# A change to a kernel

A Trainium2 kernel in raw Bass. Each change is traced through the code before it is run; then its result is given, and at the end why.

## The inputs

From the reference program:

~~~python
kernel_name = 'mk_metaformer_d1_conv_nhwc256_r2_303303'
~~~

The reference program's inputs, by name, type and shape:

~~~text
x: float32 [1, 64, 128, 128]
L0_conv_ln_w: float32 [64, 128, 128]
L0_conv_ln_b: float32 [64, 128, 128]
L0_conv_wq: float32 [128, 64]
L0_conv_wk: float32 [128, 64]
L0_conv_wv: float32 [128, 64]
L0_conv_wb: float32 [4, 64]
L0_conv_wg_w: float32 [128, 64]
L0_conv_wg_b: float32 [128]
L0_conv_wrep_w: float32 [64, 128]
L0_conv_wrep_b: float32 [64]
L0_ffn_Wg: float32 [128, 8]
L0_ffn_bg: float32 [8]
L0_ffn_W1: float32 [8, 128, 512]
L0_ffn_b1: float32 [8, 512]
L0_ffn_W2: float32 [8, 512, 128]
L0_ffn_b2: float32 [8, 128]
~~~

## The kernel

This version passes the check below. Parts that the changes do not touch are left out, as marked.

~~~python
from contextlib import ExitStack
import concourse.bass as bass
from concourse import mybir
P = 128
F32 = mybir.dt.float32
F32R = mybir.dt.float32r
F16 = mybir.dt.float16
I32 = mybir.dt.int32
ALU = mybir.AluOpType
ACT = mybir.ActivationFunctionType
AX_X = mybir.AxisListType.X
RSQRT_SEED = float(0x5F3759DF)
BIG = 3.0e38
class Chain:
    def __init__(self, engine, sem):
        self.engine, self.sem, self.count = engine, sem, 0
    def link(self, instruction):
        self.count += 1
        instruction.then_inc(self.sem, 1)
        self.engine.wait_ge(self.sem, self.count)
def wait(engine, sem, value):
# ... lines 22 to 35 stand in the diff
    HC = wq.shape[0]
    D = HC // NH
    HALF = H // 2
    R = 4
    UNITS = H // R
    NQ = R * W
    ROWSTATS = 6
    CH = 4
    CR = HALF // CH
    E, _, HID = W1.shape
    HB = HID // P
    TOKENS = C * H
    TILE = 256
    BATCHES = ((0, 16), (16, 12), (28, 12), (40, 24))
    TABLE_OF = (0, 0, 0, 1)
    PART_ROWS = (40, 24)
    PART_TILES = [2 * n * P // TILE + E - 1 for n in PART_ROWS]
    TILES = sum(PART_TILES)
    REGION = [n * P + TILE for n in PART_ROWS]
    ROW = W + 2
    PADS = 2 * E - 1
    RANK_AT = 2 * NH * (D + 1)
    IN_BUFS = 8
    YO_BUFS = 4
    B2_ROWS = 33
    assert W == P and H == P and 2 * C == P and HC == P and UNITS % 2 == 0
    with ExitStack() as ctx:
# ... lines 63 to 68 left out
        xt = sb("xt", [P, HALF, W])
        shared = sb("shared", [P, HALF, W])
# ... lines 71 to 78 left out
        rstd = sb("rstd", [P, HALF])
        tmp_a = sb("tmp_a", [P, HALF])
        tmp_b = sb("tmp_b", [P, HALF])
# ... lines 82 to 84 left out
        rstd2 = sb("rstd2", [P, HALF])
# ... lines 86 to 88 left out
        ebits = sb("ebits", [P, 4], I32)
        ebits2 = sb("ebits2", [P, 4], I32)
# ... lines 91 to 108 left out
        tiles_i = sb("tiles_i", [P, E], I32)
        tiles_f = [sb(f"tiles_f{k}", [P, E]) for k in range(4)]
        token_id = sb("token_id", [P, HALF])
# ... lines 112 to 115 left out
        w_at = sb("w_at", [1, TILES], I32)
        b1_at = sb("b1_at", [1, TILES], I32)
        row_at = sb("row_at", [1, TILES], I32)
        count_at = sb("count_at", [1, 2 * E], I32)
        delta = sb("delta", [1, E])
        blank = sb("blank", [P, 2, W + 1])
        pad_place = sb("pad_place", [P, 2 * PADS, 2], I32)
        region_base = [sb(f"region_base{k}", [P, E]) for k in range(2)]
        carry = [sb(f"carry{k}", [P, E]) for k in range(len(BATCHES) + 2)]
# ... lines 125 to 133 left out
        tiles_j = sb("tiles_j", [P, E], I32)
        x1_memory = ExitStack()
        x1 = x1_memory.enter_context(nc.sbuf_tensor("x1", [P, HALF, W], F32))
# ... lines 137 to 140 left out
        bias_rows = bias_memory.enter_context(nc.sbuf_tensor("bias_rows", [2 * NH, HALF * W], F32))
        bias_memory.close()
        pay = [sb("pay0", [P, PART_ROWS[0], ROW])]
        most = max(n for _, n in BATCHES)
# ... lines 145 to 147 left out
        oh = [sb(f"oh{k}", [P, most, E]) for k in range(2)]
        oh_sum = sb("oh_sum", [P, most + 1, E], F16)
        top = [sb(f"top{k}", [P, most]) for k in range(2)]
        key = sb("key", [P, most])
        gate_e = sb("gate_e", [P, most])
        weight = [sb(f"weight{k}", [P, HALF]) for k in range(2)]
        posf = sb("posf", [P, most])
        pos = [sb(f"pos{k}", [P, HALF], I32) for k in range(2)]
# ... lines 156 to 172 left out
        dve_square_junk = L[1][:].rearrange("p h i k -> p (h i k)")[:, 0:CR * W // 2]
        square_junk = L[0][:].rearrange("p h i k -> p (h i k)")[:, 0:CR * W // 2]
# ... lines 175 to 178 left out
        turned = sba("turned", [P, 1])
# ... lines 180 to 185 left out
        before, bg_f = gt[0][:, 0, :], gt[0][:, 1, :]
# ... lines 187 to 189 left out
        pay += [sbm(f"pay{k}", [P, PART_ROWS[1], ROW]) for k in (1, 2)]
# ... lines 191 to 198 left out
        row_place = [r.bitcast(I32) for r in rows_in]
        routed = [nc.dram_tensor(f"routed{k}", [E * REGION[k] + (E - 1) * TILE, ROW], F32, kind="Internal").ap() for k in range(2)]
        expert_out = nc.dram_tensor("expert_out", [2 * TOKENS + 2 * PADS * TILE, W], F32, kind="Internal").ap()
# ... lines 202 to 261 left out
        rows_scaled = sem("rows_scaled")
# ... lines 263 to 266 left out
        lg_ready = sem("lg_ready")
        gap_ready = sem("gap_ready")
        gate_exp = sem("gate_exp")
        picks_ready = sem("picks_ready")
        ranks_full = sem("ranks_full")
        ranks_read = sem("ranks_read")
        meta_ready = sem("meta_ready")
        copied = sem("copied")
        scattered = [[sem(f"scattered{b}_{k}") for k in range(2)] for b in range(len(BATCHES))]
# ... lines 276 to 298 left out
        def chunk(c):
            return slice(c * CR, (c + 1) * CR)
        TAIL_ROWS = (HALF - 36) // CH
        def tail(c):
            return slice(36 + c * TAIL_ROWS, 36 + (c + 1) * TAIL_ROWS)
        def tail_slot(c, k):
            return slice((2 * c + k) * TAIL_ROWS, (2 * c + k + 1) * TAIL_ROWS)
# ... lines 306 to 314 left out
        def rows(u, p):
            if isinstance(u, int):
                return slice((u // 2) * R, (u // 2) * R + R)
# ... lines 318 to 321 left out
        BODY_ROWS = 12
# ... lines 323 to 333 left out
                e = step(s, s % BODY, e)
                if extra and (s - LOOPS[1]) % 2:
                    extra((s - LOOPS[1]) // BODY, (s - LOOPS[1]) % BODY // 2)
            for s in range(LOOPS[2], TILES + 2):
                e = step(s, s % BODY, e)
        def tile_stages(s):
            if not isinstance(s, int):
                return True, True, True, True
            return s + 1 < TILES, 0 <= s < TILES, 1 <= s <= TILES, s >= 2
        def tile_at(t):
            return slice(t, t + 1) if isinstance(t, int) else bass.ds(t, 1)
        def sent_count(b, t):
            return 32 * ((t - b) // YO_BUFS + 1) if t >= b else 0
        def expert_of(engine, table, t, step):
            return engine.value_load(table[0:1, tile_at(t)], min_val=0, max_val=(E - 1) * step)
        GROUPS = HALF // R
        def plan():
            stats, scale, rows_at, turns, gates, picks, ranks, second = ({} for _ in range(8))
            for g in range(GROUPS - 1):
                stats[2 * g + 5] = g
            for b, (first, n) in enumerate(BATCHES[:3]):
                m, c = n // R, 2 * ((first + n) // R - 1) + 5
                scale[c] = b
                for q in range(m):
# ... lines 358 to 367 stand in the diff
        def scatter_plan():
            open_, second_at, at = [], {}, {}
            waiting = [[b, k, 0, rank_step[b] + 1 if k == 0 else None] for b in range(3) for k in range(2)]
            for s in range(LAST):
                at[s] = []
                quota = 5 if s < UNITS else 8
                for item in waiting:
                    b, k, done, start = item
                    while start is not None and start <= s and item[2] < BATCHES[b][1] and len(at[s]) < quota:
                        at[s].append((b, k, item[2]))
                        item[2] += 1
                    if k == 0 and item[2] == BATCHES[b][1] and waiting[2 * b + 1][3] is None:
                        second_at.setdefault(min(s + 2, LAST - 1), []).append(b)
                        waiting[2 * b + 1][3] = min(s + 2, LAST - 1) + 1
            rest = [(b, k, i) for b, k, done, _ in waiting for i in range(done, BATCHES[b][1])]
            return at, second_at, rest
        scatters_at, second_at, scatters_left = scatter_plan()
        assert sorted(b for bs in second_at.values() for b in bs) == [0, 1, 2]
        def meta_count(b, k):
            order = sorted([(rank_step[c], 0, c) for c in range(3)] + [(s, 1, c) for s in second_at for c in second_at[s]])
            return order.index(next(o for o in order if o[1] == k and o[2] == b)) + 1
        def part_row(b, i):
            return BATCHES[b][0] + i - (PART_ROWS[0] if TABLE_OF[b] else 0)
        def row_statistics(first, stop):
# ... lines 392 to 398 stand in the diff
            chain.link(nc.vector.tensor_scalar(mean[:, k], mean[:, k], 0.5, None, ALU.mult))
            chain.link(nc.vector.tensor_tensor(tmp_a[:, k], me, mo, ALU.subtract))
            chain.link(nc.vector.scalar_tensor_tensor(tmp_a[:, k], tmp_a[:, k], 0.25, tmp_a[:, k], ALU.mult, ALU.mult))
# ... lines 402 to 407 stand in the diff
            chain.link(nc.vector.tensor_scalar(bits2, bits, -125.0, None, ALU.add))
            chain.link(nc.vector.tensor_scalar(bits, bits2, 1, None, ALU.arith_shift_right))
            chain.link(nc.vector.tensor_scalar(bits2, bits, -1.0, 141.0, ALU.mult, ALU.add))
            chain.link(nc.vector.tensor_scalar(scale.bitcast(I32), bits2, 23, None, ALU.arith_shift_left))
        @block.sync
        def _(sp):
            for c in range(CH):
                for f in range(2):
                    sp.dma_start(xt[f * C:(f + 1) * C, chunk(c), :], xv[f, :, chunk(c), :]).then_inc(x_in[c], 16)
                if c == 0:
                    for n, w in enumerate((wq, wk, wv, wg_w)):
                        for f in range(2):
                            sp.dma_start(wraw[:, n, f, :], w).then_inc(w_in, 16)
            for f in range(2):
                sp.dma_start(brep[f * C:(f + 1) * C, :], wrep_b.rearrange("(c o) -> c o", o=1)).then_inc(w_in, 16)
            sp.dma_start(wrep_raw, wrep_w).then_inc(w_in, 16)
            sp.dma_start(bgrow[:], wg_b.rearrange("(o c) -> o c", o=1)).then_inc(w_in, 16)
            for n in range(2):
                sp.wait_ge(bias_copied, (n + 1) * HALF // R // 2)
                some = slice(n * HALF // 2, (n + 1) * HALF // 2)
                for f in range(2):
                    for h in range(NH):
                        sp.dma_start(biasN[f * C + some.start:f * C + some.stop, h, :],
                                     bias_rows[f * NH + h:f * NH + h + 1, :].rearrange(
# ... lines 432 to 446 left out
            def pad_rows(k, at, n):
                where = routed[k][at].rearrange("(k p) w -> p k w", p=P)
                sp.dma_start(where[:, :, 0:W + 1], blank[:]).then_inc(padded[k], 16)
                sp.dma_start(where[:, :, W + 1:W + 2], pad_place[:, k * PADS + n, :].bitcast(F32).unsqueeze(2),
                             allow_slow_non_contiguous=True).then_inc(padded[k], 16)
            for k in range(2):
                for n in range(E - 1):
                    pad_rows(k, slice(E * REGION[k] + n * TILE, E * REGION[k] + (n + 1) * TILE), E + n)
            def pad_regions(k):
                sp.wait_ge(counts_ready, k + 1)
                for e in range(E):
                    at = sp.value_load(count_at[0:1, k * E + e:k * E + e + 1], min_val=0, max_val=PART_ROWS[k] * P)
                    pad_rows(k, bass.ds(at + e * REGION[k], TILE), e)
# ... lines 460 to 463 left out
            def load_rows(t):
                k = int(t >= PART_TILES[0])
                wait(sp, y_sent[t % YO_BUFS], sent_count(t % YO_BUFS, t - IN_BUFS))
                at = sp.value_load(row_at[0:1, t:t + 1], min_val=0, max_val=E * REGION[k] + (E - 2) * TILE)
                sp.dma_start(rows_in[t % IN_BUFS], routed[k][bass.ds(at, TILE)].rearrange("(k p) w -> p k w", p=P)
# ... lines 469 to 472 left out
            for b in range(3):
                for k in range(2):
                    sp.wait_ge(scattered[b][k], 16 * BATCHES[b][1])
# ... lines 476 to 482 left out
            for k in range(2):
                sp.wait_ge(scattered[3][k], 16 * BATCHES[3][1])
# ... lines 485 to 488 left out
            for g in range(3):
                if g == 2:
                    sp.wait_ge(y0_added, 4)
                for k in range(2):
                    for f in range(2):
                        slot = slice((2 * (g % 2) + k) * BODY_ROWS, (2 * (g % 2) + k + 1) * BODY_ROWS)
# ... lines 495 to 498 left out
            for g in range(3):
                sp.wait_ge(y0_added, 4 * g + 4)
                some = slice(g * BODY_ROWS, (g + 1) * BODY_ROWS)
# ... lines 502 to 514 left out
        def _(pool):
# ... lines 516 to 534 left out
            for f in range(2):
                chain.link(nc.gpsimd.iota(token_id[f * C:(f + 1) * C, :], [[1, HALF]], base=f * HALF,
# ... lines 537 to 548 left out
            def copy_x1(u, p):
                if p == 0:
                    wait(pool, xs_ready, u)
                    nc.gpsimd.tensor_copy(xf[:].rearrange("p (r w) -> p r w", w=W), x1[:, rows(u, 0), :]).then_inc(xf_ready, 1)
            def low_x(u, p):
                hi = slice(p * C, (p + 1) * C)
                lo = slice((1 - p) * C, (2 - p) * C)
                pool.wait_ge(xs_high, u + 1)
                wait(pool, og_ready, 2 * (u - 2))
                nc.gpsimd.tensor_tensor(xs[p][lo], xf[hi], xs[p][hi], ALU.subtract).then_inc(xs_ready, 1)
            def gate(u, p, half):
# ... lines 560 to 563 left out
                k = slice(2 * half, 2 * half + 2)
                nc.gpsimd.tensor_tensor(og[p][:, k, :], gt[p][:, k, :], on[half][:], ALU.mult).then_inc(og_part, 1)
                pool.wait_ge(og_part, 2 * u + half + 1)
                nc.gpsimd.tensor_tensor(og[p][:, k, :], og[p][:, k, :], on[half][:], ALU.add).then_inc(og_ready, 1)
            def normal_rows(g):
                pool.wait_ge(rows_scaled, sum(1 for c in scale_at if c < {g_: t for t, g_ in rows_at.items()}[g]))
                for i in range(g * R, (g + 1) * R):
                    last = nc.gpsimd.tensor_scalar(pay[0][:, i, 0:W], xt[:, i, :], mean[:, i:i + 1], rstd[:, i:i + 1],
                                                   ALU.subtract, ALU.mult)
                last.then_inc(xn_ready, 1)
            def scatter_rows(b, k, i):
                pool.wait_ge(meta_ready, meta_count(b, k) if b < 3 else 7)
                source = pay[0] if b < 3 else pay[1 + k]
                row = BATCHES[b][0] + i
                pool.indirect_dma_start(routed[TABLE_OF[b]], bass.IndirectOffsetOnAxis(ap=pos[k][:, row:row + 1], axis=0),
                                        source[:, part_row(b, i), :], None).then_inc(scattered[b][k], 16)
            def step(s, p):
# ... lines 581 to 583 left out
                if p == 1 and s < UNITS:
                    for b in range(3):
                        for k in range(2):
                            wait(pool, scattered[b][k], 16 * sum((b, k) == at[:2] for t in range(s) for at in scatters_at[t]))
# ... lines 588 to 599 left out
            def send_rows(t):
# ... lines 601 to 603 left out
                for k in range(2):
                    pool.indirect_dma_start(
                        expert_out,
                        bass.IndirectOffsetOnAxis(ap=row_place[t % IN_BUFS][:, k, W + 1:W + 2], axis=0),
                        yo[t % YO_BUFS][:, k, :], None).then_inc(y_sent[t % YO_BUFS], 16)
            late = [(3, k, i) for k in range(2) for i in range(BATCHES[3][1])]
            begin, spread = 3, PART_TILES[0] - 12
            for t in range(TILES):
                u = max(t - begin, 0)
                for b, k, i in late[min(len(late), len(late) * u // spread):min(len(late), len(late) * max(t + 1 - begin, 0) // spread)]:
# ... lines 614 to 618 left out
        def _(act):
# ... lines 620 to 638 left out
            for c in range(CH):
                act.wait_ge(x1_ready, c + 1)
                for k in range(2 if c < CH // 2 else 0):
                    last = nc.scalar.activation(square_junk.rearrange("p (r w) -> p r w", w=W),
# ... lines 643 to 651 left out
            def high_x(u, p):
                act.wait_ge(xf_ready, (u - p) // 2 + 1)
                wait(act, vg_full, 2 * (u - 1))
                hi = slice(p * C, (p + 1) * C)
# ... lines 656 to 675 left out
                    last = nc.scalar.activation(L[p][:, h, i, :], L[p][:, h, i, :], ACT.Exp, scale=-1.0,
                                                bias=lmin[p][:, h * R + i:h * R + i + 1])
                last.then_inc(exp_done, 1)
            def copy_og(u, p):
                act.wait_ge(ogt_full, u + 1)
                wait(act, oproj_done, u)
                nc.scalar.activation(ogT[:], B[:], ACT.Copy).then_inc(ogt_ready, 1)
            def copy_turned(g, bank):
                act.wait_ge(xn_T, g + 1)
                wait(act, lg_full, g)
                nc.scalar.activation(xnT[:], bank, ACT.Copy).then_inc(xnT_ready, 1)
            def gate_exponential(b):
                act.wait_ge(gap_ready, b + 1)
                nc.scalar.activation(gate_e[:, 0:BATCHES[b][1]], key[:, 0:BATCHES[b][1]], ACT.Exp).then_inc(gate_exp, 1)
            def weight_squares(n):
                raw = w_raw[n][:].rearrange("p a r w -> p (a r w)")
                last = nc.scalar.activation(w_h[n][:].rearrange("p b e d -> p (b e d)"), raw, ACT.Square,
                                            accum_out=wsq[:, n:n + 1])
                if n == 0:
                    chain.link(last)
                else:
                    last.then_inc(wsq_ready, 1)
            def step(s, p):
                unit(s, p, 2, exponentials, 3)
                unit(s, p, 1, gate_and_high_v, 0)
                unit(s, p, 2, high_p, 0)
                unit(s, p, 0, high_x)
                unit(s, p, 2, high_p, 1)
                if s in ranks_at:
                    gate_exponential(ranks_at[s])
                unit(s, p, 1, gate_and_high_v, 1)
                unit(s, p, 3, copy_og)
                if s - 1 in turns_at:
                    copy_turned(turns_at[s - 1], PT[0][:])
                unit(s, p, 1, exponentials, 0)
                unit(s, p, 0, copy_qk, 0)
                unit(s, p, 1, exponentials, 1)
                unit(s, p, 0, copy_qk, 1)
                unit(s, p, 2, high_p, 2)
                unit(s, p, 2, high_p, 3)
                unit(s, p, 1, exponentials, 2)
                if s == UNITS:
                    act.wait_ge(ffn_in, 2 * HB * 16)
                    act.wait_ge(xf_ready, UNITS // 2)
                    weight_squares(0)
                if s == UNITS + 1:
                    weight_squares(1)
            attention_steps(step)
            act.wait_ge(hscale_ready, 1)
            for n in range(2):
                nc.scalar.activation(w_h[n][:].rearrange("p b e d -> p (b e d)"), w_raw[n][:].rearrange("p a r w -> p (a r w)"),
                                     ACT.Copy, scale=hscale[:, n:n + 1]).then_inc(w_high, 1)
            for g in range(10, GROUPS):
                copy_turned(g, PT[g % 2][:])
            def tile_step(s, m, _=None):
                tokens, first, second, weighting = tile_stages(s)
                q = m % 2
                if tokens:
                    t, p = s + 1, 1 - q
                    act.wait_ge(fxT_full, t + 1)
                    nc.scalar.activation(fx_h[p][:], AB[p][:, 0:TILE], ACT.Copy).then_inc(fx_high, 1)
                if first:
                    t, p = s, q
                    e = expert_of(act, b1_at, s, HB)
                    for pair in range(2):
                        act.wait_ge(h_full, 2 * t + pair + 1)
                        for k in range(2):
                            b = 2 * pair + k
# ... lines 744 to 746 left out
                if weighting:
# ... lines 748 to 750 left out
                    for k in range(2):
                        last = nc.scalar.activation(yo[b][:, k, :], PT[p][:, k * P:(k + 1) * P], ACT.Copy,
                                                    scale=rows_in[(m - 2) % IN_BUFS][:, k, W:W + 1])
                    last.then_inc(y_ready, 1)
                if isinstance(s, int) and s == 1:
                    gate_exponential(3)
                    act.wait_ge(xn_ready, GROUPS)
                    nc.scalar.activation(pay[2][:, :, 0:W], pay[1][:, :, 0:W], ACT.Copy).then_inc(copied, 1)
# ... lines 759 to 764 left out
        def _(dve):
            chain = Chain(dve, dve_step)
            for c in range(CH):
# ... lines 768 to 771 left out
                if loaded:
                    chain.link(last)
                    row_scales(chain, slice(loaded[0] * CR, (loaded[-1] + 1) * CR), 1e-6)
                k = chunk(c)
                for i in range(c * CR, (c + 1) * CR):
                    last = nc.vector.tensor_scalar(x1[:, i, :], xt[:, i, :], mean[:, i:i + 1], rstd[:, i:i + 1],
                                                   ALU.subtract, ALU.mult)
# ... lines 779 to 781 left out
            chain.link(nc.vector.tensor_tensor(tmp_a[:], rstd[:], rstd[:], ALU.mult))
            chain.link(nc.vector.tensor_tensor(tmp_b[:], tmp_a[:], var[:], ALU.mult))
            nc.vector.tensor_reduce(gstat[:, 0:1], tmp_b[:], AX_X, ALU.add).then_inc(rowvar_ready, 1)
# ... lines 785 to 788 left out
            chain.link(nc.vector.tensor_tensor(bg_l[:], bg_f, bg_h[:], ALU.subtract))
            chain.link(nc.vector.tensor_copy(ones_r[:], ones[:]))
            dve.wait_ge(rowvar_summed, 1)
            chain.link(nc.vector.tensor_scalar(gstat[:, 1:2], B[:, 0:1], 1.0 / (P * HALF), 1e-5, ALU.mult, ALU.add))
            rsqrt(nc, chain, grstd[:], gstat[:, 1:2], gtmp[:, 0:1], gtmp2[:, 0:1])
            dve.wait_ge(lnw_used, CH)
            for c in range(CH):
                k = chunk(c)
                dve.wait_ge(lnb_in[c % 2], 32 * (c // 2 + 1))
                nc.vector.scalar_tensor_tensor(x1[:, k, :], x1[:, k, :], grstd[:, 0:1], lnb_at[c],
                                               ALU.mult, ALU.add).then_inc(x1_ready, 1)
            dve.wait_ge(x1_ready, CH)
            for k in range(CH, 2 * CH):
                half = x1[:, k * CR // 2:(k + 1) * CR // 2, :].rearrange("p r w -> p (r w)")
                chain.link(nc.vector.tensor_tensor_reduce(
                    dve_square_junk, half, half, scale=1.0, scalar=0.0, op0=ALU.mult, op1=ALU.add,
                    accum_out=xsq[:, k:k + 1]))
            dve.wait_ge(squares_ready, 1)
            nc.vector.tensor_reduce(sums[:, 3:4], xsq[:], AX_X, ALU.add).then_inc(sums_ready, 1)
# ... lines 808 to 819 left out
            for f in range(2):
                k = slice(f * C, (f + 1) * C)
                last = nc.vector.tensor_tensor(w4l[k, f], w4[k], w4h[k], ALU.subtract)
# ... lines 823 to 828 left out
            def low_v(u, p, half):
                dve.wait_ge(vg_high, 2 * u + half + 1)
                av = A[:].rearrange("p (r s c) -> p r s c", r=2, s=2)
                nc.vector.tensor_tensor(vl[p][:, 2 * half:2 * half + 2, :, 0:D],
                                        av[:, :, 0, :].rearrange("p r (h d) -> p r h d", d=D),
                                        vh[p][:, 2 * half:2 * half + 2, :, 0:D], ALU.subtract).then_inc(vg_low, 1)
            def low_p(u, p, i):
                dve.wait_ge(ph_ready, 4 * u + i + 1)
                nc.vector.tensor_tensor(pl[i % 2][:], PT[i % 2][:], ph[i % 2][:], ALU.subtract).then_inc(pl_ready, 1)
            def logits(u, p, h):
# ... lines 839 to 845 left out
                    nc.vector.memset(turn[h // 2][:], 0.0)
                for i in range(R):
                    last = nc.vector.tensor_tensor_reduce(
                        out=L[p][:, h, i, :], in0=S[h][:, i * P:(i + 1) * P], in1=biasN[:, h, :],
                        scale=logit_scale[:, 0:1], scalar=BIG, op0=ALU.add, op1=ALU.min,
                        accum_out=lmin[p][:, h * R + i:h * R + i + 1])
                last.then_inc(logits_ready, 1)
            def normalise(u, p, half):
                dve.wait_ge(pv_done, 4 * u + 2 * half + 2)
                ov = B[:, 0:2 * NH * (D + 1)].rearrange("p (r h d) -> p r h d", r=2, h=NH)
                wait(dve, og_ready, 2 * u + half - 1)
                nc.vector.reciprocal(rden[half][:], ov[:, :, :, D]).then_inc(rden_ready, 1)
                dve.wait_ge(rden_ready, 2 * u + half + 1)
                nc.vector.tensor_tensor(on[half][:].rearrange("p r (h d) -> p r h d", d=D), ov[:, :, :, 0:D],
                                        rden[half][:].unsqueeze(3).broadcast_to([P, 2, NH, D]), ALU.mult).then_inc(norm_done, 1)
            def residual(u, p):
                dve.wait_ge(oproj_done, u + 1)
                k = slice(p * C, (p + 1) * C)
                dst = xt[k, rows(u, p), :].rearrange("p r w -> p (r w)")
                nc.vector.scalar_tensor_tensor(dst, B[k, :], brep[k, 0:1], dst, ALU.add, ALU.add).then_inc(res_done, 1)
            def step(s, p):
                unit(s, p, 1, logits, 1)
                unit(s, p, 2, low_p, 0)
                unit(s, p, 2, low_p, 1)
# ... lines 870 to 878 stand in the diff
                    take_logits(gates_at[s], A)
                if s in ranks_at:
                    take_ranks(ranks_at[s], A)
                unit(s, p, 2, low_p, 3)
                unit(s, p, 0, logits, 0)
# ... lines 884 to 896 stand in the diff
            over = lambda v, n: v.unsqueeze(1).broadcast_to([P, n, E])
# ... lines 898 to 903 stand in the diff
                nc.vector.memset(turned[:], 0.0).then_inc(rows_scaled, 1)
            def normal_rows(g, to):
                for i in range(g * R, (g + 1) * R):
                    last = nc.vector.tensor_scalar(to[:, i - (PART_ROWS[0] if to is pay[1] else 0), 0:W], xt[:, i, :],
                                                   mean[:, i:i + 1], rstd[:, i:i + 1], ALU.subtract, ALU.mult)
                last.then_inc(xn_ready, 1)
            def take_logits(g, bank):
                dve.wait_ge(lg_full, g + 1)
                if g == 0:
                    chain.link(nc.vector.tensor_copy(bgate_all[:], bank[:, RANK_AT + R * E:RANK_AT + (R + 1) * E]))
                b = next(b for b, (first, n) in enumerate(BATCHES) if first <= g * R < first + n)
# ... lines 915 to 940 stand in the diff
                dve.wait_ge(ranks_full, b + 1)
                if b in (1, 2):
                    dve.wait_ge(ranks_read, b)
                ranks = bank[:, RANK_AT:RANK_AT + n * E].rearrange("p (i e) -> p i e", e=E)
# ... lines 945 to 967 stand in the diff
                        last = nc.vector.tensor_scalar(pay[1 + j][:].bitcast(I32)[:, :, W + 1], token_id[:, rows],
                                                       float(j * TOKENS), None, ALU.add)
                        if j:
# ... lines 971 to 976 stand in the diff
                dve.wait_ge(scattered[b][0], 16 * n)
                chain.link(nc.vector.tensor_copy(pay[0][:, rows, W], weight[1][:, rows]))
                nc.vector.tensor_scalar(pay[0][:].bitcast(I32)[:, rows, W + 1], token_id[:, rows], float(TOKENS), None,
                                        ALU.add).then_inc(meta_ready, 1)
            def tile_table(t, end):
                n = PART_TILES[t]
                mine = slice(t * PART_TILES[0], t * PART_TILES[0] + n)
                tf, tg, th, ti = tiles_f
                dve.wait_ge(ranks_read, 3 + t)
                chain.link(nc.vector.tensor_tensor(counts[:], end[:], region_base[t][:], ALU.subtract))
                nc.vector.tensor_copy(count_at[:, t * E:(t + 1) * E], counts[0:1, :]).then_inc(counts_ready, 1)
                chain.link(nc.vector.tensor_scalar(tiles_i[:], counts[:], float(TILE - 1), None, ALU.add))
                chain.link(nc.vector.tensor_scalar(tiles_j[:], tiles_i[:], TILE.bit_length() - 1, None, ALU.arith_shift_right))
                chain.link(nc.vector.tensor_copy(tf[:], tiles_j[:]))
                a, b = tf, tg
                for d in (1, 2, 4):
                    nc.vector.tensor_copy(b[:, 0:d], a[:, 0:d])
                    chain.link(nc.vector.tensor_tensor(b[:, d:], a[:, d:], a[:, 0:E - d], ALU.add))
                    a, b = b, (th if a is tf else a)
                chain.link(nc.vector.tensor_scalar(delta[:], tf[0:1, :], -float(TILE), float(REGION[t]), ALU.mult, ALU.add))
                wide = [1, n, E]
                cmp = tile_cmp[:, 0:n, :]
                chain.link(nc.vector.tensor_tensor(cmp, tile_no[:, 0:n].unsqueeze(2).broadcast_to(wide),
                                                   a[0:1, :].unsqueeze(1).broadcast_to(wide), ALU.is_ge))
                chain.link(nc.vector.tensor_reduce(tile_expert[:, 0:n], cmp, AX_X, ALU.add))
                chain.link(nc.vector.tensor_tensor(cmp, cmp, delta[:].unsqueeze(1).broadcast_to(wide), ALU.mult))
                chain.link(nc.vector.tensor_reduce(tile_row[:, 0:n], cmp, AX_X, ALU.add))
                chain.link(nc.vector.scalar_tensor_tensor(tile_row[:, 0:n], tile_no[:, 0:n], float(TILE), tile_row[:, 0:n],
                                                          ALU.mult, ALU.add))
# ... lines 1006 to 1012 left out
            chain.link(nc.vector.tensor_scalar(gstat[:, 3:4], gstat[:, 0:1], float(4 * W), 1e-12, ALU.mult, ALU.add))
# ... lines 1014 to 1016 left out
            nc.vector.tensor_reduce(b1_sum[:], b1_sq[:], AX_X, ALU.add).then_inc(b1_summing, 1)
            dve.wait_ge(b1_summed, 1)
            chain.link(nc.vector.scalar_tensor_tensor(gstat[:, 6:7], A[:, 2:3], 4.0, gstat[:, 3:4], ALU.mult, ALU.add))
# ... lines 1020 to 1024 left out
            scale_rows(3)
            for g in range(10, GROUPS):
                normal_rows(g, pay[1])
            def split_weights(n, half):
                dve.wait_ge(w_high, n + 1)
                size = HB * E * P // 2
                part = slice(half * size, (half + 1) * size)
                nc.vector.scalar_tensor_tensor(w_l[n][:].rearrange("p b e d -> p (b e d)")[:, part],
                                               w_raw[n][:].rearrange("p a r w -> p (a r w)")[:, part], hscale[:, n:n + 1],
                                               w_h[n][:].rearrange("p b e d -> p (b e d)")[:, part], ALU.mult, ALU.subtract
                                               ).then_inc(w_split, 1)
            def split_bias():
# ... lines 1037 to 1039 left out
                lo = slice(B2_ROWS - 1, B2_ROWS)
                chain.link(nc.vector.tensor_tensor(b2_parts[lo], b2_e[lo], b2_parts[lo], ALU.subtract))
                chain.link(nc.vector.tensor_copy(ones_x[:], ones[0:B2_ROWS, :]))
            for g in range(10, GROUPS):
                take_logits(g, B)
                if g < GROUPS - 2:
                    split_weights(*divmod(g - 10, 2))
                elif g == GROUPS - 2:
                    split_bias()
            def tile_step(s, m, _=None):
                tokens, first, second, weighting = tile_stages(s)
                q = m % 2
                if tokens:
                    t, p = s + 1, 1 - q
                    dve.wait_ge(fx_high, t + 1)
                    nc.vector.tensor_tensor(fx_l[p][:], AB[p][:, 0:TILE], fx_h[p][:], ALU.subtract).then_inc(fx_ready, 1)
                if first:
                    t, p = s, q
                    for pair in range(2):
                        b = slice(2 * pair, 2 * pair + 2)
# ... lines 1060 to 1062 left out
                        nc.vector.scalar_tensor_tensor(hl[p][:, b, :], hf[p][:, b, :], hscale[:, 2:3], hh[p][:, b, :],
                                                       ALU.mult, ALU.subtract).then_inc(hl_ready, 1)
                if isinstance(s, int) and s == 0:
                    pick(3)
                if isinstance(s, int) and s == 1:
                    take_ranks(3, B)
                    positions(3)
                    tile_table(1, carry[4])
            def add_first(g, j):
                half, k = divmod(j, 2)
                size = BODY_ROWS // 2
                rows = slice(g * BODY_ROWS + half * size, g * BODY_ROWS + (half + 1) * size)
                at = (2 * (g % 2) + k) * BODY_ROWS + half * size
# ... lines 1076 to 1078 left out
                nc.vector.scalar_tensor_tensor(xt[:, rows, :], shared[:, at:at + size, :], y_scale[:, 0:1], xt[:, rows, :],
                                               ALU.mult, ALU.add).then_inc(y0_added, 1)
            tile_steps(dve, tile_step, add_first)
            for c in range(CH):
                dve.wait_ge(y_in[c], 64)
                for k in range(2):
                    last = nc.vector.scalar_tensor_tensor(xt[:, tail(c), :], shared[:, tail_slot(c, k), :], y_scale[:, 0:1],
                                                          xt[:, tail(c), :], ALU.mult, ALU.add)
# ... lines 1087 to 1091 left out
        def _(pe):
# ... lines 1093 to 1120 left out
            def project_vg(u, p, half):
                if half == 0:
                    pe.wait_ge(qk_ready, 2 * u + 2)
                    wait(pe, lg_ready, sum(1 for t in gates_at if t <= u))
                    wait(pe, ranks_read, sum(1 for t in ranks_at if t <= u))
# ... lines 1126 to 1134 left out
                for part in (bg_h, bg_l):
                    last = nc.tensor.matmul(av[:, :, 1, :], ones_r[:], part[:].unsqueeze(1).broadcast_to([P, 2, P]),
                                            start=False, stop=part is bg_l, **flags)
                last.then_inc(vg_full, 1)
            def scores(u, p, pair):
# ... lines 1140 to 1143 left out
                for i in range(R):
                    c = slice(i * P, (i + 1) * P)
                    for h in (2 * pair, 2 * pair + 1):
                        d = slice(h * D, (h + 1) * D)
# ... lines 1148 to 1158 left out
            def values(u, p, i):
# ... lines 1160 to 1166 left out
                for h in range(NH):
                    k = slice(h * P, (h + 1) * P)
# ... lines 1169 to 1182 left out
            def turn_rows(g, bank, source):
                pe.wait_ge(xn_ready, g + 1)
                for i in range(R):
                    row = g * R + i - (0 if source is pay[0] else PART_ROWS[0])
                    last = nc.tensor.transpose(bank[:, i * P:(i + 1) * P], source[:, row, 0:W], identity[:])
# ... lines 1188 to 1197 left out
            def rank(b, bank):
                n = BATCHES[b][1]
                pe.wait_ge(picks_ready, b + 1)
                flags = dict(skip_group_check=True)
                flat = oh_sum[:].rearrange("p i e -> p (i e)")
                nc.tensor.matmul(bank[:, RANK_AT:RANK_AT + (n + 1) * E], before_h[:], flat[:, 0:(n + 1) * E], start=True, stop=False, **flags)
                for i in range(n):
                    m = n - i
                    last = nc.tensor.matmul(
                        bank[:, RANK_AT + (i + 1) * E:RANK_AT + (n + 1) * E].rearrange("p (m e) -> p m e", e=E), ones_h[:],
                        oh_sum[:, i, :].unsqueeze(1).broadcast_to([P, m, E]), start=False, stop=i == n - 1, **flags)
                last.then_inc(ranks_full, 1)
            def step(s, p):
# ... lines 1211 to 1217 left out
                if (s in gates_at or s in ranks_at) and s < UNITS:
# ... lines 1219 to 1221 left out
                if s in ranks_at:
                    rank(ranks_at[s], A)
# ... lines 1224 to 1231 left out
                if s in turns_at:
                    wait(pe, pl_ready, 4 * (s - 1) + 1)
                    turn_rows(turns_at[s], PT[0], pay[0])
# ... lines 1235 to 1242 left out
            for g in range(10, GROUPS):
                wait(pe, xnT_ready, g - 1)
                turn_rows(g, PT[g % 2], pay[1])
                if g > 10:
                    wait(pe, lg_ready, g - 1)
                    gate_logits(g - 1, B)
            pe.wait_ge(lg_ready, GROUPS - 1)
# ... lines 1250 to 1252 left out
            def tile_step(s, m, e_second=None):
                tokens, first, second, weighting = tile_stages(s)
                q = m % 2
                e_first = None
                if tokens:
                    t, p, b = s + 1, 1 - q, (m + 1) % IN_BUFS
                    pe.wait_ge(rows_loaded[b], 16 * (t // IN_BUFS + 1) if isinstance(t, int) else (t - b) * (16 // IN_BUFS) + 16)
                    if isinstance(t, int) and t == 1:
                        pe.wait_ge(lg_ready, GROUPS)
                    if isinstance(t, int) and t == 3:
                        pe.wait_ge(ranks_read, 4)
                    for k in range(2):
                        last = nc.tensor.transpose(AB[p][:, k * P:(k + 1) * P], rows_in[b][:, k, 0:W], identity[:])
                    last.then_inc(fxT_full, 1)
                if first:
# ... lines 1268 to 1278 left out
                if second:
                    t, p = s - 1, 1 - q
                    if e_second is None:
# ... lines 1282 to 1287 left out
                    for b in range(HB):
                        block_at = bass.ds(e_second + b * E * P, P)
                        for h_part, w_part in ((hh, w2_h), (hl, w2_h), (hh, w2_l)):
                            for k in range(2):
                                last = nc.tensor.matmul(PT[p][:, k * P:(k + 1) * P], h_part[p][:, b, k * P:(k + 1) * P],
                                                        w_part[:, block_at], start=False,
                                                        stop=b == HB - 1 and w_part is w2_l, skip_group_check=True)
# ... lines 1295 to 1320 left out
~~~

## The check

Each version is built for the chip and then run in the instruction-level simulator with its race detector on. The run must end, and the outputs must be finite and agree with the reference within bounds. A version can fail by a data race, a semaphore race, a deadlock, NaN or inf, wrong values, a read of memory that it has not written, or a refusal by the build. The simulator fills memory that was never written with NaN and refuses most reads of bytes that still belong to an earlier tile.

## Change 1, to the kernel above

~~~diff
--- before.py
+++ after.py
@@ -22,14 +22,18 @@
     if isinstance(value, int) and value <= 0:
         return
     engine.wait_ge(sem, value)
-def rsqrt(nc, chain, y, v, a, b):
+def rsqrt_seed(nc, chain, y, v, a):
     seed_bits = a.bitcast(I32)
     chain.link(nc.vector.tensor_scalar(seed_bits, v.bitcast(I32), 1, None, ALU.arith_shift_right))
     chain.link(nc.vector.tensor_scalar(y.bitcast(I32), seed_bits, -1.0, RSQRT_SEED, ALU.mult, ALU.add))
+def rsqrt_step(nc, chain, y, v, a, b):
+    chain.link(nc.vector.tensor_tensor(a, y, y, ALU.mult))
+    chain.link(nc.vector.scalar_tensor_tensor(b, a, -0.5, v, ALU.mult, ALU.mult))
+    chain.link(nc.vector.scalar_tensor_tensor(y, b, 1.5, y, ALU.add, ALU.mult))
+def rsqrt(nc, chain, y, v, a, b):
+    rsqrt_seed(nc, chain, y, v, a)
     for _ in range(3):
-        chain.link(nc.vector.tensor_tensor(a, y, y, ALU.mult))
-        chain.link(nc.vector.scalar_tensor_tensor(b, a, -0.5, v, ALU.mult, ALU.mult))
-        chain.link(nc.vector.scalar_tensor_tensor(y, b, 1.5, y, ALU.add, ALU.mult))
+        rsqrt_step(nc, chain, y, v, a, b)
 def build(nc, x, ln_w, ln_b, wq, wk, wv, wb, wg_w, wg_b, wrep_w, wrep_b, Wg, bg, W1, b1, W2, b2, out):
     _, C, H, W = x.shape
     NH = wb.shape[0]
@@ -358,10 +362,10 @@
                     rows_at[c + 1 + q] = first // R + q
                     turns[c + 2 + q] = first // R + q
                     gates[c + 3 + q] = first // R + q
-                pieces = ((0, 1), (2, 3))
+                pieces = ((None, None, 0), (1, 2, 3), (4, 5, None))
                 for q, piece in enumerate(pieces):
                     picks[c + m + 2 + q] = (b, piece)
-                ranks[c + m + 2 + len(pieces)] = b
+                ranks[c + m + 4] = b
             return stats, scale, rows_at, turns, gates, picks, ranks
         stats_at, scale_at, rows_at, turns_at, gates_at, picks_at, ranks_at = plan()
         rank_step = {b: s for s, b in ranks_at.items()}
@@ -392,7 +396,7 @@
             for i in range(first, stop):
                 last = nc.vector.bn_stats(rowstat[:, i, :], xt[:, i, :])
             return last
-        def row_scales(chain, k, eps):
+        def row_variances(chain, k, eps):
             me, ve = rowstat[:, k, 1], rowstat[:, k, 2]
             mo, vo = rowstat[:, k, 4], rowstat[:, k, 5]
             chain.link(nc.vector.tensor_tensor(mean[:, k], me, mo, ALU.add))
@@ -402,6 +406,8 @@
             chain.link(nc.vector.tensor_tensor(tmp_b[:, k], ve, vo, ALU.add))
             chain.link(nc.vector.scalar_tensor_tensor(var[:, k], tmp_b[:, k], 1.0 / W, tmp_a[:, k], ALU.mult, ALU.add))
             chain.link(nc.vector.tensor_scalar(rstd2[:, k], var[:, k], eps, None, ALU.add))
+        def row_scales(chain, k, eps):
+            row_variances(chain, k, eps)
             rsqrt(nc, chain, rstd[:, k], rstd2[:, k], tmp_a[:, k], tmp_b[:, k])
         def power_of_two(chain, scale, square, bits, bits2):
             chain.link(nc.vector.tensor_scalar(bits, square.bitcast(I32), 23, None, ALU.arith_shift_right))
@@ -870,9 +876,23 @@
                 unit(s, p, 1, low_v, 1)
                 if s in stats_at:
                     statistics(stats_at[s])
+                if s - 1 in scale_at:
+                    scale_part(scale_at[s - 1], 1)
+                if s in picks_at:
+                    pick(picks_at[s][0], picks_at[s][1][0:1])
+                if s - 1 in ranks_at:
+                    place(ranks_at[s - 1], 1)
                 unit(s, p, 1, logits, 2)
+                if s - 1 in scale_at:
+                    scale_part(scale_at[s - 1], 2)
                 unit(s, p, 3, residual)
                 unit(s, p, 1, logits, 3)
+                if s - 1 in scale_at:
+                    scale_part(scale_at[s - 1], 3)
+                if s in picks_at:
+                    pick(picks_at[s][0], picks_at[s][1][1:2])
+                if s - 1 in ranks_at:
+                    place(ranks_at[s - 1], 2)
                 unit(s, p, 2, normalise, 0)
                 unit(s, p, 2, low_p, 2)
                 if s in gates_at:
@@ -884,13 +904,13 @@
                 unit(s, p, 2, normalise, 1)
                 unit(s, p, 0, low_v, 0)
                 if s in ranks_at:
-                    positions(ranks_at[s])
+                    place(ranks_at[s], 0)
                 for b in second_at.get(s, ()):
                     second_choice(b)
                 if s in scale_at:
-                    scale_rows(scale_at[s])
+                    scale_part(scale_at[s], 0)
                 if s in picks_at:
-                    pick(*picks_at[s])
+                    pick(picks_at[s][0], picks_at[s][1][2:3])
                 if s == UNITS + 1:
                     tile_table(0, carry[3])
             spread = lambda v, n: v.unsqueeze(2).broadcast_to([P, n, E])
@@ -898,6 +918,20 @@
             def statistics(g):
                 dve.wait_ge(res_done, 2 * g + 2)
                 chain.link(row_statistics(g * R, (g + 1) * R))
+            def scale_part(b, part):
+                first, n = BATCHES[b]
+                k = slice(first, first + n)
+                y, v, a, c = rstd[:, k], rstd2[:, k], tmp_a[:, k], tmp_b[:, k]
+                if part == 0:
+                    row_variances(chain, k, 1e-5)
+                elif part == 1:
+                    rsqrt_seed(nc, chain, y, v, a)
+                    rsqrt_step(nc, chain, y, v, a, c)
+                elif part == 2:
+                    rsqrt_step(nc, chain, y, v, a, c)
+                else:
+                    rsqrt_step(nc, chain, y, v, a, c)
+                    nc.vector.memset(turned[:], 0.0).then_inc(rows_scaled, 1)
             def scale_rows(b):
                 first, n = BATCHES[b]
                 row_scales(chain, slice(first, first + n), 1e-5)
@@ -915,26 +949,29 @@
                 at = g * R - BATCHES[b][0]
                 nc.vector.tensor_tensor(lg[:, at:at + R, :], bank[:, RANK_AT:RANK_AT + R * E].rearrange("p (i e) -> p i e", e=E),
                                         over(bgate_all[:], R), ALU.add).then_inc(lg_ready, 1)
-            def pick(b, pieces=(0, 1, 2, 3)):
+            def pick(b, pieces=(0, 1, 2, 3, 4, 5)):
                 first, n = BATCHES[b]
-                dve.wait_ge(lg_ready, (first + n) // R)
                 l, a, c, k = lg[:, 0:n, :], r_a[:, 0:n, :], r_b[:, 0:n, :], key[:, 0:n]
                 for piece in pieces:
-                    j, part = divmod(piece, 2)
+                    if piece is None:
+                        continue
+                    j, part = divmod(piece, 3)
                     t = top[j][:, 0:n]
                     if part == 0:
+                        dve.wait_ge(lg_ready, (first + n) // R)
                         chain.link(nc.vector.tensor_reduce(t, l, AX_X, ALU.max))
                         chain.link(nc.vector.tensor_tensor(a, l, spread(t, n), ALU.is_equal))
+                    elif part == 1:
                         chain.link(nc.vector.tensor_tensor(c, a, over(order8[:], n), ALU.mult))
-                        continue
-                    chain.link(nc.vector.tensor_reduce(k, c, AX_X, ALU.max))
-                    chain.link(nc.vector.tensor_tensor(oh[j][:, 0:n, :], c, spread(k, n), ALU.is_equal))
-                    if j == 0:
-                        chain.link(nc.vector.scalar_tensor_tensor(l, oh[0][:, 0:n, :], -BIG, l, ALU.mult, ALU.add))
-                        continue
-                    chain.link(nc.vector.memset(oh_sum[:, n:n + 1, :], 0.0))
-                    nc.vector.tensor_tensor(oh_sum[:, 0:n, :], oh[0][:, 0:n, :], oh[1][:, 0:n, :], ALU.add).then_inc(picks_ready, 1)
-                    nc.vector.tensor_tensor(k, top[1][:, 0:n], top[0][:, 0:n], ALU.subtract).then_inc(gap_ready, 1)
+                        chain.link(nc.vector.tensor_reduce(k, c, AX_X, ALU.max))
+                    else:
+                        chain.link(nc.vector.tensor_tensor(oh[j][:, 0:n, :], c, spread(k, n), ALU.is_equal))
+                        if j == 0:
+                            chain.link(nc.vector.scalar_tensor_tensor(l, oh[0][:, 0:n, :], -BIG, l, ALU.mult, ALU.add))
+                        else:
+                            chain.link(nc.vector.memset(oh_sum[:, n:n + 1, :], 0.0))
+                            nc.vector.tensor_tensor(oh_sum[:, 0:n, :], oh[0][:, 0:n, :], oh[1][:, 0:n, :], ALU.add).then_inc(picks_ready, 1)
+                            nc.vector.tensor_tensor(k, top[1][:, 0:n], top[0][:, 0:n], ALU.subtract).then_inc(gap_ready, 1)
             def take_ranks(b, bank):
                 n, t = BATCHES[b][1], TABLE_OF[b]
                 base = region_base[t] if b in (0, 3) else carry[b]
@@ -945,23 +982,23 @@
                 chain.link(nc.vector.tensor_tensor(r_a[:, 0:n, :], ranks, over(base[:], n), ALU.add))
                 nc.vector.tensor_tensor(carry[b + 1][:], bank[:, RANK_AT + n * E:RANK_AT + (n + 1) * E], base[:],
                                         ALU.add).then_inc(ranks_read, 1)
-            def positions(b):
+            def place(b, part):
                 first, n = BATCHES[b]
-                rows, t = slice(first, first + n), TABLE_OF[b]
+                rows = slice(first, first + n)
                 a, c, f = r_a[:, 0:n, :], r_b[:, 0:n, :], posf[:, 0:n]
-                for j in range(2):
-                    chain.link(nc.vector.tensor_tensor(c, a, oh[j][:, 0:n, :], ALU.mult))
+                if part < 2:
+                    chain.link(nc.vector.tensor_tensor(c, a, oh[part][:, 0:n, :], ALU.mult))
                     chain.link(nc.vector.tensor_reduce(f, c, AX_X, ALU.add))
-                    chain.link(nc.vector.tensor_copy(pos[j][:, rows], f))
+                    chain.link(nc.vector.tensor_copy(pos[part][:, rows], f))
+                    return
                 dve.wait_ge(gate_exp, b + 1)
                 e, k = gate_e[:, 0:n], key[:, 0:n]
                 chain.link(nc.vector.tensor_scalar(k, e, 1.0, None, ALU.add))
                 chain.link(nc.vector.reciprocal(weight[0][:, rows], k))
                 chain.link(nc.vector.tensor_tensor(weight[1][:, rows], e, weight[0][:, rows], ALU.mult))
                 if b < 3:
-                    at = slice(first, first + n)
-                    chain.link(nc.vector.tensor_copy(pay[0][:, at, W], weight[0][:, rows]))
-                    nc.vector.tensor_copy(pay[0][:].bitcast(I32)[:, at, W + 1], token_id[:, rows]).then_inc(meta_ready, 1)
+                    chain.link(nc.vector.tensor_copy(pay[0][:, rows, W], weight[0][:, rows]))
+                    nc.vector.tensor_copy(pay[0][:].bitcast(I32)[:, rows, W + 1], token_id[:, rows]).then_inc(meta_ready, 1)
                 else:
                     for j in range(2):
                         chain.link(nc.vector.tensor_copy(pay[1 + j][:, :, W], weight[j][:, rows]))
@@ -971,6 +1008,9 @@
                             last.then_inc(meta_ready, 1)
                         else:
                             chain.link(last)
+            def positions(b):
+                for part in range(3):
+                    place(b, part)
             def second_choice(b):
                 first, n = BATCHES[b]
                 rows = slice(first, first + n)
~~~

### Trace

1. Diff, hunk by hunk.
 - `rsqrt` is split into `rsqrt_seed` and `rsqrt_step`; same chained VectorE operations.
 - `plan()`: `pieces` becomes `((None, None, 0), (1, 2, 3), (4, 5, None))`; `ranks` key becomes `c + m + 4`.
 - `row_scales` is split; `row_variances` ends at `rstd2`.
 - VectorE `step`: `scale_part` 1 to 3, `pick` slots 0 and 1, and `place` 1 and 2 enter the front half; slot 2, `place` 0 and `scale_part` 0 stay at the end.
 - `scale_part` touches `mean, var, rstd, rstd2, tmp_a, tmp_b, rows_scaled`.
 - `pick` has six pieces, touching `lg, r_a, r_b, key, top, oh, oh_sum, picks_ready, gap_ready`.
 - `positions` becomes `place` in three parts, touching `r_a, r_b, posf, pos, weight, pay, gate_exp, meta_ready`, plus a wrapper.

2. The plan, in numbers, with R = 4 and UNITS = 32. Batch 0 (0, 16): m = 4, c = 2*3+5 = 11. Scale is at 11, rows at 12 to 15, gates at 14 to 17, picks at 17, 18, 19, ranks at 19. Batch 1 (16, 12): m = 3, c = 17, picks at 22, 23, 24, ranks at 24. Batch 2 (28, 12): c = 23, picks at 28, 29, 30, ranks at 30. The old `c + m + 2 + len(pieces)` with two pieces is also c + m + 4, so the rank steps do not move. The last pick pieces do move: old pieces ended at the end of step 18; the new pieces 4 and 5 run inside step 19, the rank step itself.

3. `rsqrt` split. Seed, then three steps, same operands and same chain. In `scale_part` the seed and first step are in part 1, one step in part 2, one in part 3: three in all. Between parts `tmp_a`, `tmp_b` and `rstd2` must survive. `row_variances` is next called for scale at 17, while parts 1 to 3 of batch 0 end at step 12. Nothing printed between writes those rows, and each link waits before the next instruction. Values agree.

4. Pick pieces. `divmod(piece, 3)` gives j = 0 for 0 to 2 and j = 1 for 3 to 5. Parts 0, 1, 2 hold the old operations in the old order. Does another user overwrite `r_a` or `r_b` between pieces? Batch 0 picks run 17 to 19; `take_ranks` of batch 0 comes later in step 19 than piece 5. `place` 0 and 1 run at the end of 19 and in 20, and the next pick begins at 22. These buffers are used serially in the printed code.

5. `meta_ready` order. `meta_count` sorts by rank step, yet `place` 2 now increments one step later. Scatters of batch 0 start at 20: 5, 5, 5, 1, done at 23, so `second_at[25] = [0]`. `place(1, 2)` now runs at step 25 also. In the VectorE step it stands before `normalise` 0, while `second_choice` comes after `normalise` 1, so batch 1 still increments second. Batch 1, k = 0 gets 5 at step 25, 4 at 29 and 3 at 30, giving `second_at[32] = [1]`; `place(2, 2)` is at 31. The counts still match.

6. Who waits for the moved `gap_ready` and `picks_ready`? ScalarE's `gate_exponential(b)` has `act.wait_ge(gap_ready, b + 1)` and runs under `if s in ranks_at`, so at step 19 it waits for `gap_ready` of 1. The only printed increment is in piece 5, which VectorE now issues at step 19 as `picks_at[s][1][1:2]`.

7. ScalarE order at step 19, from its `step`: `exponentials` 3 (stage 2), `gate_and_high_v` 0 (stage 1), `high_p` 0, `high_x`, `high_p` 1, then `gate_exponential(0)`, then `unit(s, p, 1, gate_and_high_v, 1)`, then `copy_og` and the rest. Every later instruction on ScalarE, including half 1 of the stage 1 unit, stands behind the `gap_ready` wait on a queue that is strict FIFO by the Trainium skill's page on PSUM.

8. VectorE order at step 19: `logits` 1, `low_p` 0, `low_p` 1, `unit(s, p, 1, low_v, 1)`, statistics, piece 4, `logits` 2, `residual`, `logits` 3, then piece 5 with `gap_ready`. Piece 5 is therefore issued only after `low_v` half 1 of the stage 1 unit.

9. Does `low_v` half 1 depend on what ScalarE holds back? `low_v` begins with `dve.wait_ge(vg_high, 2 * u + half + 1)`. A stage 1 unit at step 19 is u = 18 if stage k means unit s - k, so the wait is for 38. The body of `gate_and_high_v` is left out, but its name, its half argument, and the per-half count 2u + half + 1 make one increment per call. Calls for units 0 to 17 give 36, half 0 of unit 18 gives 37, and 38 comes from half 1, behind `gate_exponential(0)`.

10. Could the stages be counted differently on the two engines? Both use `unit(s, p, 1, ...)` for the two half 1 calls, and both test `s in ranks_at` or `s in picks_at` on the same dictionaries. VectorE's half 0 is at stage 0, at the end of step s, and meets ScalarE's half 0 at stage 1, the start of step s + 1. That skew fits the old code: `gap_ready` at the end of VectorE's step 18 followed `low_v(18, 0)`, which needs 37, given by ScalarE in step 19 before `gate_exponential(0)`. The old order had no cycle; the move crosses the half 1 pair.

11. The cycle: ScalarE waits for `gap_ready` 1; VectorE would give it after `low_v(18, 1)`; that waits for `vg_high` 38; ScalarE would give it after its wait. No timing breaks the cycle, because both orders are program orders on two queues. Batches 1 and 2 repeat it at 24 and 30.

12. Remaining places. `rank(b, A)` on TensorE waits for `picks_ready` in the same step, and its position relative to `scores` is left out, so a second cycle there is undecided. Pool's `normal_rows` waits for `rows_scaled`, now in the middle of step 12, and its place in the Pool step is left out. `place` 2 waits for `gate_exp`, one step later than before, which is only looser. Batch 3 calls `pick(3)` with all six pieces and `positions(3)` with all three parts, in the old order; no new operand kind appears, and no allocation is added.

13. Weighing: data and ordering within VectorE hold up, and the meta counts stay right. The ScalarE and VectorE cycle at step 19 is met on every schedule, before any output is stored. Its one unprinted link is the `vg_high` increment per half. The forecast is a deadlock.

Verdict before the run: it deadlocks (chance of passing: 5 in 100).

### Result

The version deadlocked.

~~~text
DeadlockException: Deadlock detected!
simulate(): machine quiescent with 13 timeline(s) still parked — deadlock:
  Core 0: DVE waits for ACT, ACT waits for DVE.
  The program has branches, so an instruction said to be still to come may never run.
  Core 0: DVE is stuck at I-8269 (TensorTensor, kernel.py:838): vg_high (Sem135) is 37 and must be >= 38. ACT I-4455 (Activation, kernel.py:673) would add 1, but comes 3 instructions after I-4451, where ACT is stuck; 26 more instructions would add to it.
  Core 0: ACT is stuck at I-4451 (Activation, kernel.py:695): gap_ready (Sem166) is 0 and must be >= 1. DVE I-8297 (TensorTensor, kernel.py:974) would add 1, but comes 29 instructions after I-8269, where DVE is stuck; 3 more ins
~~~

## Trying a fix

Step 11 found this fault. In the message, `vg_high` at 37 of 38 stops DVE and `gap_ready` at 0 of 1 stops ACT; the last line is cut. The gate exponential must follow `low_v` half 1's supplier and precede `place` 2; one step later does both.

~~~diff
--- before.py
+++ after.py
@@ -708,6 +708,6 @@
                 unit(s, p, 0, high_x)
                 unit(s, p, 2, high_p, 1)
-                if s in ranks_at:
-                    gate_exponential(ranks_at[s])
+                if s - 1 in ranks_at:
+                    gate_exponential(ranks_at[s - 1])
                 unit(s, p, 1, gate_and_high_v, 1)
                 unit(s, p, 3, copy_og)
~~~

At step 20 `gap_ready` needs only step 19 of VectorE, while `place` 2 follows `low_v` half 1 and so finds `gate_exp` given. Counts stay in batch order, and `key` is not rewritten before `place` 2. The open risk is TensorE: `rank` waits for `picks_ready`, now behind `residual` and `logits` 3, and left-out lines decide whether their suppliers precede it. That leaves a pass somewhat likelier than a second deadlock. Chance of passing: 64 in 100.

The patched version passed the check.

The pass confirms the cure: the `gap_ready` wait stays, and VectorE's step 19 no longer needs anything behind it. TensorE's open order, which rested on left-out lines, did not deadlock; the patched version was not run on a chip. All of the change's spreading is kept; the exponential gives up its place one step ahead of `place` 2. A place behind `copy_og` in the rank step looks possible.

## Why change 1 failed

The rule comes from the code: each engine runs its own program in order, so a wait may not stand ahead of an instruction whose increment the signaller needs before it gives the awaited signal.

Before the change, both second-choice pieces of batch 0 ended in step 18, after `low_v` half 0, whose count ScalarE supplies before `gate_exponential`. That protected the wait.

A chip would hang too (not run): the cycle lies in the program orders, and the Trainium skill's hang page names unsatisfiable semaphore waits as a cause.

The trace in hindsight. The forecast was right. Steps 6 to 9 decided it, with step 11 joining the four links. One sentence of step 3 is false, without effect on the forecast: `tmp_a` and `tmp_b` need not survive between the parts, since `rsqrt_seed` and each `rsqrt_step` write them before reading them; what must survive is `mean`, `rstd2` and, from part 1 on, `rstd`. Step 9 rested on the left-out body of `gate_and_high_v`, guessing one increment per call; the message confirms that ScalarE adds 1 to `vg_high` behind its wait. Step 13 calls that increment the one unprinted link, which is false: `unit` is left out too, so that stage 1 at step 19 means unit 18 was a second assumption, as the "if" in step 9 says. The counts 37 and 38 in the message bear it out. Step 11's repeats at 24 and 30 follow from the plan, but the failing run stopped before them. Step 13's "before any output is stored" rests on left-out lines. The doubts in step 12, over `rank(b, A)` and Pool's `rows_scaled`, name no fault; the patched version keeps both placements and passed, so neither deadlocks in the simulator.

To carry over. When a signalling instruction is moved later in an in-order engine's program, list every wait it now stands behind, and check that none of the increments those waits need is held, directly or through another engine, behind a wait for the moved signal.
